# A change to a kernel

A Trainium2 kernel in Tile for eight cores. Each change is traced through the code before it is run; then its result is given, and at the end why.

## The inputs

From the reference program:

~~~python
kernel_name = 'mk_conv_preact_d4_conv_nchw256_f1c7cb'
~~~

The reference program's inputs, by name, type and shape, before any split over the cores:

~~~text
x: bfloat16 [4, 256, 56, 56]
L0_conv_reduce_w: bfloat16 [64, 256]
L0_conv_reduce_b: bfloat16 [64]
L0_conv_span_w: bfloat16 [784, 64]
L0_conv_span_b: bfloat16 [784]
L1_conv_w1: bfloat16 [256, 256, 3, 3]
L1_conv_g1: bfloat16 [256]
L1_conv_b1: bfloat16 [256]
L1_conv_rm1: bfloat16 [256]
L1_conv_rv1: bfloat16 [256]
L1_conv_w2: bfloat16 [256, 256, 3, 3]
L1_conv_g2: bfloat16 [256]
L1_conv_b2: bfloat16 [256]
L1_conv_rm2: bfloat16 [256]
L1_conv_rv2: bfloat16 [256]
L2_conv_w1: bfloat16 [64, 256]
L2_conv_bn1_gamma: bfloat16 [64]
L2_conv_bn1_beta: bfloat16 [64]
L2_conv_bn1_mean: bfloat16 [64]
L2_conv_bn1_var: bfloat16 [64]
L2_conv_w2: bfloat16 [784, 64]
L2_conv_b2: bfloat16 [784]
L2_conv_bn2_gamma: bfloat16 [256]
L2_conv_bn2_beta: bfloat16 [256]
L2_conv_bn2_mean: bfloat16 [256]
L2_conv_bn2_var: bfloat16 [256]
L3_conv_W: bfloat16 [256, 256]
L3_conv_b: bfloat16 [256]
~~~

## The kernel

This version passes the check below.

~~~python
import numpy as np
import ml_dtypes
import concourse.bass as bass
from concourse import mybir
from concourse.libnrt import PhysicalAddress, get_dma_mask_from_physical, logical_to_physical_core_id
BF = mybir.dt.bfloat16
F32 = mybir.dt.float32
ACT = mybir.ActivationFunctionType
OP = mybir.AluOpType
AX = mybir.AxisListType.X
POOL = mybir.EngineType.Pool
GROUPS = [list(range(8))]
H = W = 56
R = 28
NPX = R * W
def input_shard_spec():
    return {"x": (("core_a", "core_b"), None, None, None)}
def _tables():
    bf = ml_dtypes.bfloat16
    p = np.arange(128)
    cf = np.zeros((128, 130), np.float32)
    cf[:, 0] = (p // 16) % 2 == 0
    cf[:, 1] = (p // 16) % 2 == 1
    cf[:, 2:130] = (p[:, None] // 8 == p[None, :] // 8) / (8.0 * H * W)
    core = np.zeros((8, 128, 2), np.float32)
    for r in range(8):
        core[r, :, 0] = r % 2
        core[r, :, 1] = 1 - r % 2
    ident = np.eye(128, dtype=np.float32).astype(bf)
    k = np.arange(56)
    ang = 2 * np.pi * ((k[:, None] * k[None, :]) % 56) / 56
    cs = np.zeros((120, 112), np.float32)
    for e in range(2):
        cs[64 * e:64 * e + 56] = np.concatenate([np.cos(ang), np.sin(ang)], 1)
    cs = cs.astype(bf)
    rows = np.zeros((2, 128, 28), np.float32)
    for s in range(2):
        for e in range(2):
            y = np.concatenate([2 * np.arange(14) + e + 28 * s, 2 * np.arange(14) + e + 28 * (1 - s)])
            rows[s, 32 * e:32 * e + 28] = np.cos(ang[y, 28 * s:28 * s + 28])
            rows[s, 64 + 32 * e:64 + 32 * e + 28] = -np.sin(ang[y, 28 * s:28 * s + 28])
    return cf, core, ident, cs, rows.astype(bf)
def _phys(logical):
    return logical_to_physical_core_id(logical, 0, trn_type="TRN2")
def _route(arm, logical):
    ph = _phys(logical)
    pa = PhysicalAddress.from_phys(ph)
    return dict(pid=pa.pnc, routing_id=pa.rid, dma_engine_mask=get_dma_mask_from_physical(int(arm) % 128, ph))
def kernel(tc, ins, outs):
    nc = tc.nc
    out = outs[0]
    x = ins["x"]
    t_cf, t_core, t_id, t_cs, t_rows = _tables()
    d_cf = nc.inline_tensor(t_cf, name="tab_cf")
    d_core = nc.inline_tensor(t_core, name="tab_core")
    d_id = nc.inline_tensor(t_id, name="tab_id")
    d_cs = nc.inline_tensor(t_cs, name="tab_cs")
    d_rows = nc.inline_tensor(t_rows, name="tab_rows")
    pid = nc.sync.partition_id()
    half = pid % 2
    with (
        tc.sbuf_pool(name="keep", bufs=1) as kp,
        tc.sbuf_pool(name="tmp", bufs=3) as tp,
        tc.psum_pool(name="ps", bufs=1) as pp,
    ):
        def psum_tr():
            return pp.tile([128, 1024], BF, name="tr", tag="pb", bufs=2)
        def psum_a():
            return pp.tile([128, 2, 512], F32, name="pa", tag="pa", bufs=3)
        def psum_b():
            return pp.tile([128, 512], F32, name="pb", tag="pb", bufs=2)
        xres = kp.tile([128, 2, NPX], BF, name="xres")
        for ct in range(2):
            xc = x[0, 128 * ct:128 * ct + 128, :, :].rearrange("c h w -> c (h w)")
            nc.sync.dma_start(out=xres[:, ct, :], in_=xc[:, bass.ds(half * NPX, NPX)])
        xh0 = kp.tile([128, 2, 6 * W], BF, name="xh0")
        nc.scalar.dma_start(out=xh0[:], in_=x[0, :, 25:31, :].rearrange("(t p) h w -> p t (h w)", p=128))
        ident = kp.tile([128, 128], BF, name="ident")
        nc.scalar.dma_start(out=ident[:], in_=d_id[:, :])
        core = kp.tile([128, 2], F32, name="core")
        nc.sync.dma_start(out=core[:], in_=d_core[bass.ds(pid, 1), :, :].rearrange("o p f -> (o p) f"))
        cf = kp.tile([128, 130], F32, name="cf")
        sm, tmk = core[:, 0:1], core[:, 1:2]
        me, mo = cf[:, 0:1], cf[:, 1:2]
        warm = kp.tile([128, 1], F32, name="warm")
        nc.vector.memset(warm[:], 1.0)
        nc.scalar.activation(out=warm[:], in_=warm[:], func=ACT.Sqrt)
        def load_inv(pre, red, span, bias):
            r = kp.tile([64, 256], BF, name=pre + "_r")
            nc.scalar.dma_start(out=r[:], in_=ins[red][:, :])
            s = kp.tile([98, 8, 64], BF, name=pre + "_s")
            nc.scalar.dma_start(out=s[:], in_=ins[span][:, :].rearrange("(t p) c -> p t c", p=98))
            b = kp.tile([65, 784], BF, name=pre + "_b", tag="span_b")
            nc.scalar.dma_start(out=b[64:65, :], in_=ins[bias][:].rearrange("(o c) -> o c", o=1))
            T = kp.tile([128, 16, 136], BF, name=pre + "_T", tag="inv_T")
            nc.vector.memset(T[:], 0.0)
            rT = kp.tile([128, 2, 64], BF, name=pre + "_rT")
            return dict(r=r, s=s, b=b, T=T, rT=rT)
        def prep_inv(d):
            ps = psum_tr()
            for ct in range(2):
                nc.tensor.transpose(ps[:, 64 * ct:64 * ct + 64], d["r"][:, 128 * ct:128 * ct + 128], ident[0:64, 0:64])
            nc.vector.tensor_copy(out=d["rT"][:].rearrange("p a b -> p (a b)"), in_=ps[:, 0:128])
            ps2 = psum_tr()
            for t in range(8):
                nc.tensor.transpose(ps2[0:64, 98 * t:98 * t + 98], d["s"][:, t, :], ident[0:98, 0:98])
            Tv = d["T"][:, :, 21:21 + 98].rearrange("p g (y x) -> p g y x", x=14)
            for t in range(2):
                gs = slice(8 * t, 8 * t + 8)
                nc.vector.tensor_copy(out=Tv[0:64, gs, :, 0:7], in_=ps2[0:64, 392 * t:392 * t + 392].rearrange("p (g y x) -> p g y x", y=7, x=7))
                nc.vector.tensor_copy(out=Tv[64:65, gs, :, 0:7], in_=d["b"][64:65, 392 * t:392 * t + 392].rearrange("p (g y x) -> p g y x", y=7, x=7))
        i0 = load_inv("L0", "L0_conv_reduce_w", "L0_conv_span_w", "L0_conv_span_b")
        nc.sync.dma_start(out=cf[:], in_=d_cf[:, :])
        rb0 = kp.tile([64, 1], BF, name="rb0")
        nc.sync.dma_start(out=rb0[:], in_=ins["L0_conv_reduce_b"][:].rearrange("(c o) -> c o", o=1))
        xn = kp.tile([128, 2, 34, 62], BF, name="xn")
        for ct in range(2):
            nc.gpsimd.memset(xn[:, ct, :, 0:3], 0.0)
            nc.gpsimd.memset(xn[:, ct, :, 59:62], 0.0)
        h65 = kp.tile([128, NPX], BF, name="h65")
        nc.vector.memset(h65[64:128, :], 0.0)
        nc.vector.memset(h65[64:65, :], 1.0)
        cs = kp.tile([120, 112], BF, name="cs")
        rows = kp.tile([128, 28], BF, name="rows")
        w3T = kp.tile([128, 2, 256], BF, name="w3T")
        ones = kp.tile([128, 120], BF, name="ones")
        mimg = kp.tile([120, 32], BF, name="mimg")
        rowsx = xn[:].rearrange("p a b c -> p (a b c)")[:, 0:3584].rearrange("p (a b) -> p a b", b=128)
        mid = kp.tile([128, 4 * 8 * 784], BF, name="mid")
        wT = [mid[:, 4608 * i:4608 * i + 4608].rearrange("p (c t o) -> p c t o", c=2, t=9) for i in range(2)]
        x1n = mid[:, 9216:12928].rearrange("p (c h w) -> p c h w", c=2, w=58)
        h1 = mid[:, 12928:16408].rearrange("p (c h w) -> p c h w", c=2, w=58)
        wraw = [mid[:, 16408 + 2304 * i:16408 + 2304 * i + 2304].rearrange("p (a b) -> p a b", b=9) for i in range(2)]
        w3 = mid[:, 22584:23096].rearrange("p (a b) -> p a b", a=2)
        nc.vector.memset(mid[:, 22584:], 0.0)
        for ct in range(2):
            for t in (x1n, h1):
                nc.gpsimd.memset(t[:, ct, :, 0:1], 0.0)
                nc.gpsimd.memset(t[:, ct, :, 57:58], 0.0)
        def conv_weights(i, wr, act):
            k = 0
            for ot in range(2):
                for ct in range(2):
                    for t0, n in ((0, 8), (8, 1)):
                        ps = psum_tr()
                        for t in range(n):
                            nc.tensor.transpose(ps[:, 128 * t:128 * t + 128], wr[ot][:, 128 * ct:128 * ct + 128, t0 + t], ident[:])
                        e = nc.scalar.copy if k in act else nc.vector.tensor_copy
                        k += 1
                        e(out=wT[i][:, ct, t0:t0 + n, 128 * ot:128 * ot + 128], in_=ps[:, 0:128 * n].rearrange("p (t o) -> p t o", o=128))
        def load_conv_weights(wn, wr):
            for ot in range(2):
                (nc.scalar if ot else nc.sync).dma_start(out=wr[ot].rearrange("p a b -> p (a b)"),
                                   in_=ins[wn][128 * ot:128 * ot + 128, :, :, :].rearrange("o c h w -> o (c h w)"))
        def exchange(parts, name):
            with tc.collective(replica_groups=GROUPS, shared_outs=[p[0] for p in parts], sems=len(parts), alternate_barrier_sems=True) as cc:
                for arm in tc.SwitchCoreId([POOL], n=128):
                    to = _route(arm, arm.logical ^ 1)
                    assert bin(to["dma_engine_mask"]).count("1") == 16
                    for sem, (dst, src) in zip(cc.sems, parts):
                        cc.remote_dma(dst, src(arm.logical % 2), remote_sem=sem, **to)
                for sem, (dst, src) in zip(cc.sems, parts):
                    cc.wait_inc(sem, 16, acquire=[dst])
        def coeffs(mine, theirs):
            g = psum_b()
            nc.tensor.matmul(g[:, 0:4], cf[:, 2:130], mine, start=True, stop=False)
            nc.tensor.matmul(g[:, 0:4], cf[:, 2:130], theirs, start=False, stop=True)
            gv = g[:, 0:4].rearrange("p (a b) -> p a b", b=2)
            ab = tp.tile([128, 2, 6], F32, name="ab")
            sq = tp.tile([128, 2, 2], F32, name="sq")
            nc.scalar.activation(out=sq[:, :, 0], in_=gv[:, :, 0], func=ACT.Square)
            nc.vector.scalar_tensor_tensor(out=sq[:, :, 1], in0=gv[:, :, 1], scalar=1e-5, in1=sq[:, :, 0], op0=OP.add, op1=OP.subtract)
            nc.scalar.activation(out=sq[:, :, 1], in_=sq[:, :, 1], func=ACT.Sqrt)
            nc.vector.reciprocal(out=ab[:, :, 0], in_=sq[:, :, 1])
            nc.vector.scalar_tensor_tensor(out=ab[:, :, 1], in0=gv[:, :, 0], scalar=-1.0, in1=ab[:, :, 0], op0=OP.mult, op1=OP.mult)
            return ab
        def halo_coeffs(ab):
            nc.vector.tensor_scalar(out=ab[:, :, 2:4], in0=ab[:, :, 0:2], scalar1=sm, scalar2=None, op0=OP.mult)
            nc.vector.tensor_scalar(out=ab[:, :, 4:6], in0=ab[:, :, 0:2], scalar1=tmk, scalar2=None, op0=OP.mult)
        def affine(dst, src, ab, ct, k):
            nc.vector.tensor_scalar(out=dst, in0=src, scalar1=ab[:, ct, k:k + 1], scalar2=ab[:, ct, k + 1:k + 2], op0=OP.mult, op1=OP.add)
        def img(t, ct, r0, n):
            return t[:, ct, r0 * W:(r0 + n) * W].rearrange("p (h w) -> p h w", w=W)
        def normalize(dst, p0, ab, nh, top, bot, pieces):
            for r0, n in pieces:
                for ct in range(2):
                    affine(dst[:, ct, nh + r0:nh + r0 + n, p0:p0 + W], img(xres, ct, r0, n), ab, ct, 0)
            halo_coeffs(ab)
            for ct in range(2):
                affine(dst[:, ct, 0:nh, p0:p0 + W], top(ct), ab, ct, 2)
                affine(dst[:, ct, nh + R:, p0:p0 + W], bot(ct), ab, ct, 4)
        sums = [kp.tile([128, 2, 2], F32, name=f"sums{i}") for i in range(4)]
        theirs = [kp.tile([128, 6], F32, name=f"theirs{i}") for i in range(4)]
        def flat4(t):
            return t[:].rearrange("p a b -> p (a b)")
        for ct in range(2):
            junk = mid[:, 4608:4608 + 1568]
            nc.vector.tensor_scalar(out=junk, in0=xres[:, ct, :], scalar1=1.0, scalar2=0.0, op0=OP.mult, op1=OP.add, accum_out=sums[0][:, ct, 0:1])
            junk = mid[:, 4608 + 1568 * (ct + 1):4608 + 1568 * (ct + 2)] if ct == 0 else mid[:, 21016:21016 + 1568]
            nc.scalar.activation(out=junk, in_=xres[:, ct, :], func=ACT.Square, accum_out=sums[0][:, ct, 1:2])
        exchange([(theirs[0][:, 0:4], lambda s: flat4(sums[0]))], "x0")
        load_conv_weights("L1_conv_w1", wraw)
        prep_inv(i0)
        conv_weights(0, wraw, (0, 3, 4, 7))
        ab = coeffs(flat4(sums[0]), theirs[0][:, 0:4])
        normalize(xn, 3, ab, 3, lambda ct: img(xh0, ct, 0, 3), lambda ct: img(xh0, ct, 3, 3), ((0, R),))
        def involution(ip, d, hfun, epilogue, acc, dve):
            xT = ip.tile([124, 17, 256], BF, name="xT", tag="xT")
            k = 0
            for p0, n in ((2, 4), (6, 4), (10, 4), (14, 3), (0, 2)):
                ps = psum_tr()
                for i in range(n):
                    for ct in range(2):
                        nc.tensor.transpose(ps[0:124, 256 * i + 128 * ct:256 * i + 128 * ct + 128],
                                            xn[:, ct, 2 * (p0 + i):2 * (p0 + i) + 2, :].rearrange("p a b -> p (a b)"), ident[:])
                e = (nc.scalar.copy, nc.vector.tensor_copy)[k % 2]
                k += 1
                e(out=xT[:, p0:p0 + n, :].rearrange("p a b -> p (a b)"), in_=ps[0:124, 0:256 * n])
            Xp = ip.tile([112, 7, 14, 256], BF, name="Xp", tag="Xp")
            k = 0
            for bx in range(7):
                for yi in range(8):
                    q = (nc.sync, nc.gpsimd)[k % 2]
                    k += 1
                    s0 = (yi % 2) * 62 + 8 * bx
                    q.dma_start(out=Xp[14 * yi:14 * yi + 14, bx, :, :], in_=xT[s0:s0 + 14, yi // 2:yi // 2 + 14, :])
            for c in range(4):
                ps = psum_b()
                for ct in range(2):
                    nc.tensor.matmul(ps[0:64, 0:392], d["rT"][:, ct, :], xn[:, ct, 3 + 7 * c:10 + 7 * c, 3:59], start=(ct == 0), stop=(ct == 1))
                hfun(h65[0:64, 392 * c:392 * c + 392], ps[0:64, 0:392])
            hv = h65[:].rearrange("p (by po bx xo) -> p po xo by bx", by=14, po=2, bx=7)
            A = [ip.tile([112, 98, 128], BF, name=f"A{ct}", tag=f"A{ct}") for ct in range(2)]
            cnt = [0]
            late = []
            nc.vector.memset(acc[:], 0.0)
            def gen(g):
                for po in range(2):
                    ps = psum_a()
                    for xo in range(8):
                        w0 = 21 - (14 * po + xo)
                        nc.tensor.matmul(ps[0:112, xo // 4, 98 * (xo % 4):98 * (xo % 4) + 98], d["T"][:, g, w0:w0 + 112], hv[:, po, xo, :, :], start=True, stop=True)
                    e = nc.vector.tensor_copy if cnt[0] % 9 in dve else nc.scalar.copy
                    cnt[0] += 1
                    c0 = 16 * (g % 8) + 8 * po
                    e(out=A[g // 8][:, :, c0:c0 + 8].rearrange("p n (b q) -> p n b q", b=2), in_=ps[0:112, :, 0:392].rearrange("p b (q n) -> p n b q", q=4))
            def main(bx, ct):
                ps = psum_b()
                pv = ps[:, 0:448].rearrange("p (b c) -> p b c", c=32)
                for by in range(14):
                    for st in range(4):
                        nc.tensor.matmul(pv[32 * st:32 * st + 32, by, :], Xp[:, bx, by, 128 * ct + 32 * st:128 * ct + 32 * st + 32],
                                         A[ct][:, 7 * by + bx, 32 * st:32 * st + 32], start=True, stop=True)
                r = xres[:, ct, :].rearrange("p (h w) -> p h w", w=W)[:, :, 8 * bx:8 * bx + 8]
                epilogue(bx, ct, pv[:, :, 0:16], pv[:, :, 16:32], r)
                while late:
                    late.pop(0)()
                if bx in (1, 3, 5, 6):
                    b0 = bx - bx % 2
                    v = xres[:, ct, :].rearrange("p (h w) -> p h w", w=W)[:, :, 8 * b0:8 * bx + 8]
                    def square():
                        t3 = tp.tile([128, 28, 16], BF, name="et3")
                        nc.scalar.activation(out=t3[:, :, 0:8 * (bx - b0 + 1)], in_=v, func=ACT.Square, accum_out=acc[:, ct, 1, b0 // 2:b0 // 2 + 1])
                    late.append(square)
            for g in range(8):
                gen(g)
            for i in range(8):
                gen(8 + i)
                if i:
                    main(i - 1, 0)
            for bx in range(7):
                main(bx, 1)
            while late:
                late.pop(0)()
        def rows8(t):
            return t[:].rearrange("p b (o x) -> p (b o) x", x=8)
        with tc.sbuf_pool(name="inv", bufs=1) as ip:
            def h0(o, i):
                nc.scalar.activation(out=o, in_=i, func=ACT.Identity, bias=rb0[:, 0:1], scale=1.0)
            acc1 = kp.tile([128, 2, 2, 7], F32, name="acc1")
            def ep0(bx, ct, pe, po, r):
                t = tp.tile([128, 14, 16], F32, name="et")
                nc.scalar.activation(out=t[:], in_=pe, func=ACT.Identity, scale=me)
                t2 = tp.tile([128, 14, 16], BF, name="et2")
                nc.vector.scalar_tensor_tensor(out=t2[:], in0=po, scalar=mo, in1=t[:], op0=OP.mult, op1=OP.add, accum_out=acc1[:, ct, 0, bx:bx + 1])
                nc.vector.tensor_tensor(out=r, in0=rows8(t2), in1=r, op=OP.add)
            involution(ip, i0, h0, ep0, acc1, (1, 3, 5, 7))
            def finish_stats(i, acc, carry):
                nc.vector.tensor_reduce(out=flat4(sums[i]), in_=acc, op=OP.add, axis=AX)
                if carry is not None:
                    nc.vector.tensor_tensor(out=sums[i][:, :, 0], in0=sums[i][:, :, 0], in1=carry[:, :, 0], op=OP.add)
            halo = kp.tile([128, 2, 3 * W], BF, name="halo")
            def halo_parts(nh):
                n = nh * W
                return [(halo[:, ct, 0:n], lambda s, ct=ct: xres[:, ct, 0:n] if s else xres[:, ct, NPX - n:NPX]) for ct in range(2)]
            finish_stats(1, acc1[:].rearrange("p a b c -> p (a b) c"), sums[0])
            exchange(halo_parts(2) + [(theirs[1][:, 0:4], lambda s: flat4(sums[1]))], "x1")
            ab = coeffs(flat4(sums[1]), theirs[1][:, 0:4])
            hr = lambda ct: img(halo, ct, 0, 2)
            normalize(x1n, 1, ab, 2, hr, hr, ((0, 16), (16, 12)))
            names = ["L1_conv_g1", "L1_conv_g2", "L2_conv_bn1_gamma", "L2_conv_bn2_gamma",
                     "L1_conv_b1", "L1_conv_b2", "L2_conv_bn1_beta", "L2_conv_bn2_beta",
                     "L1_conv_rm1", "L1_conv_rm2", "L2_conv_bn1_mean", "L2_conv_bn2_mean",
                     "L1_conv_rv1", "L1_conv_rv2", "L2_conv_bn1_var", "L2_conv_bn2_var", "L3_conv_b"]
            NP_ = len(names)
            prow = kp.tile([NP_, 256], BF, name="prow")
            nc.gpsimd.memset(prow[:], 0.0)
            for i, n in enumerate(names):
                L = ins[n].shape[0]
                nc.gpsimd.dma_start(out=prow[i:i + 1, 0:L], in_=ins[n][:].rearrange("(o c) -> o c", o=1))
            par = kp.tile([128, 2, NP_], F32, name="par")
            psp = psum_tr()
            for ct in range(2):
                nc.tensor.transpose(psp[:, 32 * ct:32 * ct + NP_], prow[:, 128 * ct:128 * ct + 128], ident[0:NP_, 0:NP_])
            nc.vector.tensor_copy(out=par[:], in_=psp[:, 0:64].rearrange("p (a b) -> p a b", b=32)[:, :, 0:NP_])
            bn = kp.tile([128, 2, 2, 4], F32, name="bn")
            bt = kp.tile([128, 2, 4], F32, name="bt")
            nc.vector.tensor_scalar(out=bt[:], in0=par[:, :, 12:16], scalar1=1e-5, scalar2=None, op0=OP.add)
            nc.scalar.activation(out=bt[:], in_=bt[:], func=ACT.Sqrt)
            nc.vector.reciprocal(out=bt[:], in_=bt[:])
            nc.vector.tensor_tensor(out=bn[:, :, 0, :], in0=bt[:], in1=par[:, :, 0:4], op=OP.mult)
            nc.vector.tensor_tensor(out=bt[:], in0=par[:, :, 8:12], in1=bn[:, :, 0, :], op=OP.mult)
            nc.vector.tensor_tensor(out=bn[:, :, 1, :], in0=par[:, :, 4:8], in1=bt[:], op=OP.subtract)
            bn4e = kp.tile([128, 2, 2], F32, name="bn4e")
            nc.vector.tensor_scalar(out=bn4e[:, :, 0], in0=bn[:, :, 0, 3], scalar1=me, scalar2=None, op0=OP.mult)
            nc.vector.tensor_scalar(out=bn4e[:, :, 1], in0=bn[:, :, 0, 3], scalar1=mo, scalar2=None, op0=OP.mult)
            def scale(k, ct):
                return bn[:, ct, 0, k:k + 1]
            def shift(k, ct):
                return bn[:, ct, 1, k:k + 1]
            wr2 = ip.tile([128, 2, 256, 9], BF, name="wr2", tag="A0")
            wr2 = [wr2[:, ot, :, :] for ot in range(2)]
            load_conv_weights("L1_conv_w2", wr2)
            conv_weights(1, wr2, range(8))
            def conv(ps, src, w, r0, n, mt):
                k = 0
                for ct in range(2):
                    for ky in range(3):
                        for kx in range(3):
                            nc.tensor.matmul(ps[:, mt, 0:n * W], w[:, ct, 3 * ky + kx, 128 * mt:128 * mt + 128],
                                             src[:, ct, r0 + ky:r0 + ky + n, kx:kx + W], start=(k == 0), stop=(k == 17))
                            k += 1
                return ps[:, mt, 0:n * W].rearrange("p (h w) -> p h w", w=W)
            for r0, n in ((8, 8), (16, 7), (0, 8), (23, 7)):
                ps = psum_a()
                for mt in range(2):
                    v = conv(ps, x1n, wT[0], r0, n, mt)
                    nc.scalar.activation(out=h1[:, mt, r0:r0 + n, 1:57], in_=v, func=ACT.Relu, scale=scale(0, mt), bias=shift(0, mt))
                    if r0 == 0:
                        nc.vector.tensor_scalar(out=h1[:, mt, 0, 1:57], in0=h1[:, mt, 0, 1:57], scalar1=sm, scalar2=None, op0=OP.mult)
                    if r0 == 23:
                        nc.vector.tensor_scalar(out=h1[:, mt, 29, 1:57], in0=h1[:, mt, 29, 1:57], scalar1=tmk, scalar2=None, op0=OP.mult)
            acc2 = kp.tile([128, 2, 2, 4], F32, name="acc2")
            for i, c in enumerate((1, 0, 3, 2)):
                ps = psum_a()
                for mt in range(2):
                    v = conv(ps, h1, wT[1], 7 * c, 7, mt)
                    t = tp.tile([128, 392], BF, name="ct_")
                    nc.vector.scalar_tensor_tensor(out=t[:].rearrange("p (h w) -> p h w", w=W), in0=v, scalar=scale(1, mt),
                                                   in1=x1n[:, mt, 2 + 7 * c:9 + 7 * c, 1:57], op0=OP.mult, op1=OP.add)
                    t2 = tp.tile([128, 392], BF, name="ct2_")
                    nc.scalar.activation(out=t2[:], in_=t[:], func=ACT.Relu, bias=shift(1, mt), scale=1.0, accum_out=acc2[:, mt, 0, c:c + 1])
                    r = xres[:, mt, 392 * c:392 * c + 392]
                    nc.vector.tensor_tensor(out=r, in0=r, in1=t2[:], op=OP.add)
                    t3 = tp.tile([128, 392], BF, name="ct3_")
                    nc.scalar.activation(out=t3[:], in_=r, func=ACT.Square, accum_out=acc2[:, mt, 1, c:c + 1])
            nc.scalar.dma_start(out=cs[:], in_=d_cs[:, :])
            nc.sync.dma_start(out=rows[:], in_=d_rows[bass.ds(half, 1), :, :].rearrange("o p f -> (o p) f"))
            nc.scalar.dma_start(out=w3[:], in_=ins["L3_conv_W"][:, :].rearrange("(t p) c -> p t c", p=128))
            nc.gpsimd.memset(ones[:], 1.0)
            nc.gpsimd.memset(mimg[:, 28:32], 0.0)
            ps = psum_tr()
            for ct in range(2):
                for ot in range(2):
                    nc.tensor.transpose(ps[:, 256 * ct + 128 * ot:256 * ct + 128 * ot + 128], w3[:, ot, 128 * ct:128 * ct + 128], ident[:])
            nc.vector.tensor_copy(out=w3T[:].rearrange("p a b -> p (a b)"), in_=ps[:, 0:512])
            i2 = load_inv("L2", "L2_conv_w1", "L2_conv_w2", "L2_conv_b2")
            prep_inv(i2)
            finish_stats(2, acc2[:].rearrange("p a b c -> p (a b) c"), sums[1])
            exchange(halo_parts(3) + [(theirs[2][:, 0:4], lambda s: flat4(sums[2]))], "x2")
            ab = coeffs(flat4(sums[2]), theirs[2][:, 0:4])
            hr3 = lambda ct: img(halo, ct, 0, 3)
            normalize(xn, 3, ab, 3, hr3, hr3, ((0, R),))
            def h2(o, i):
                nc.scalar.activation(out=o, in_=i, func=ACT.Relu, scale=scale(2, 0)[0:64], bias=shift(2, 0)[0:64])
            acc3 = kp.tile([128, 2, 2, 7], F32, name="acc3")
            def ep2(bx, ct, pe, po, r):
                t = tp.tile([128, 14, 16], F32, name="et")
                nc.scalar.activation(out=t[:], in_=pe, func=ACT.Identity, scale=bn4e[:, ct, 0:1], bias=shift(3, ct))
                t2 = tp.tile([128, 14, 16], BF, name="et2")
                nc.vector.scalar_tensor_tensor(out=t2[:], in0=po, scalar=bn4e[:, ct, 1:2], in1=t[:], op0=OP.mult, op1=OP.add)
                nc.vector.scalar_tensor_tensor(out=r, in0=rows8(t2), scalar=0.0, in1=r, op0=OP.max, op1=OP.add, accum_out=acc3[:, ct, 0, bx:bx + 1])
            involution(ip, i2, h2, ep2, acc3, (1, 3, 5, 7))
            nc.gpsimd.tensor_copy(out=rowsx, in_=rows[:].unsqueeze(2).to_broadcast([128, 28, 128]))
        with tc.sbuf_pool(name="fin", bufs=1) as fp:
            mine = fp.tile([128, 6], F32, name="f_mine")
            nc.vector.tensor_reduce(out=mine[:, 0:4], in_=acc3[:].rearrange("p a b c -> p (a b) c"), op=OP.add, axis=AX)
            nc.vector.tensor_scalar(out=mine[:, 4:6], in0=xres[:, :, 0], scalar1=tmk, scalar2=None, op0=OP.mult)
            exchange([(theirs[3][:, 0:6], lambda s: mine[:, 0:6])], "x3")
            ab = coeffs(mine[:, 0:4], theirs[3][:, 0:4])
            av = fp.tile([128, 2, 2], BF, name="av")
            nc.vector.tensor_scalar(out=av[:], in0=ab[:, :, 0:2], scalar1=1.0 / 256, scalar2=None, op0=OP.mult)
            pm = psum_b()
            for ct in range(2):
                nc.tensor.matmul(pm[0:120, 16:17], ones[:], av[:, ct, 1:2], start=(ct == 0), stop=(ct == 1))
            for r in range(R):
                e, m = r % 2, 56 if r % 2 else 64
                for ct in range(2):
                    nc.tensor.matmul(pm[64 * e:64 * e + m, r // 2:r // 2 + 1], xres[:, ct, W * r:W * r + m], av[:, ct, 0:1], start=(ct == 0), stop=(ct == 1))
            mconst = fp.tile([120, 1], F32, name="mconst")
            nc.vector.tensor_copy(out=mconst[:], in_=pm[0:120, 16:17])
            nc.vector.tensor_scalar(out=mimg[:, 0:14], in0=pm[0:120, 0:14], scalar1=mconst[:, 0:1], scalar2=None, op0=OP.add)
            mrem = fp.tile([120, 14], BF, name="mrem")
            exchange([(mrem[:], lambda s: mimg[:, 0:14])], "x4")
            xg = fp.tile([128, 2, NPX], BF, name="xg")
            for ct in range(2):
                affine(xg[:, ct, :], xres[:, ct, :], ab, ct, 0)
            x00 = fp.tile([128, 2], BF, name="x00")
            t0 = fp.tile([128, 2], F32, name="x00t")
            nc.vector.tensor_tensor(out=t0[:], in0=mine[:, 4:6], in1=theirs[3][:, 4:6], op=OP.add)
            nc.vector.tensor_tensor(out=t0[:], in0=t0[:], in1=ab[:, :, 0], op=OP.mult)
            nc.vector.tensor_tensor(out=x00[:], in0=t0[:], in1=ab[:, :, 1], op=OP.add)
            cfv = fp.tile([128, 2], F32, name="cfv")
            for ot in range(2):
                ps = psum_b()
                for ct in range(2):
                    nc.tensor.matmul(ps[:, 0:1], w3T[:, ct, 128 * ot:128 * ot + 128], x00[:, ct:ct + 1], start=(ct == 0), stop=(ct == 1))
                nc.scalar.activation(out=cfv[:, ot:ot + 1], in_=ps[:, 0:1], func=ACT.Sigmoid, bias=par[:, ot, 16:17], scale=1.0)
            nc.vector.tensor_copy(out=mimg[:, 14:28], in_=mrem[:])
            pt = psum_b()
            for t in range(2):
                for e in range(2):
                    p0, p1 = 64 * e, 64 * e + 56
                    nc.tensor.matmul(pt[64 * t + 32 * e:64 * t + 32 * e + 32, 0:56], mimg[p0:p1, 0:32], cs[p0:p1, 56 * t:56 * t + 56], start=True, stop=True)
            t1 = fp.tile([128, 56], BF, name="t1")
            nc.vector.tensor_copy(out=t1[:], in_=pt[:, 0:56])
            fin = fp.tile([128, 2 * NPX], BF, name="fin")
            chunks = ((0, 5), (5, 7), (12, 8), (20, 8))
            with tc.collective(replica_groups=GROUPS, shared_outs=[mid[:]], sems=4, alternate_barrier_sems=True) as cc:
                parts = []
                for c, (r0, n) in enumerate(chunks):
                    f = n * W
                    ps = psum_a()
                    for u in range(n):
                        nc.tensor.matmul(ps[:, 0, W * u:W * u + W], rowsx[:, r0 + u, :], t1[:], start=True, stop=True)
                    mine_c = fin[:, 2 * W * r0:2 * W * (r0 + n)]
                    all_c = mid[:, 16 * W * r0:16 * W * (r0 + n)].rearrange("p (r f) -> p r f", r=8)
                    parts.append((mine_c, all_c))
                    for ct in range(2):
                        sl = slice(W * r0, W * (r0 + n))
                        t = tp.tile([128, 448], BF, name="ft_")
                        nc.scalar.activation(out=t[:, 0:f], in_=ps[:, 0, 0:f], func=ACT.Identity, bias=cfv[:, ct:ct + 1], scale=1.0)
                        t2 = tp.tile([128, 448], BF, name="ft2_")
                        nc.vector.tensor_tensor(out=t2[:, 0:f], in0=t[:, 0:f], in1=xg[:, ct, sl], op=OP.mult)
                        nc.vector.tensor_tensor(out=mine_c[:, f * ct:f * ct + f], in0=t2[:, 0:f], in1=xres[:, ct, sl], op=OP.add)
                    for arm in tc.SwitchCoreId([POOL], n=128):
                        rank = arm.logical % 8
                        if rank:
                            cc.remote_dma(all_c[:, rank, :], mine_c, remote_sem=cc.sems[c], **_route(arm, arm.logical - rank))
                        else:
                            if c == 0:
                                cc.wait_entry_barrier(synchronizes=[mid[:]])
                            k = sum(bin(_route(_phys(arm.logical + k), arm.logical)["dma_engine_mask"]).count("1") for k in range(1, 8))
                            cc.wait_inc(cc.sems[c], k, acquire=[all_c[:, 1:8, :]])
                def store(c, r, src, q):
                    r0, n = chunks[c]
                    q.dma_start(out=out[r // 2, :, R * (r % 2) + r0:R * (r % 2) + r0 + n, :].rearrange("(t p) h w -> p t (h w)", p=128),
                                in_=src.rearrange("p (t f) -> p t f", t=2))
                for c in range(4):
                    store(c, 0, parts[c][0], (nc.sync, nc.sync, nc.scalar, nc.scalar)[c])
                for c in range(4):
                    for r in range(1, 8):
                        store(c, r, parts[c][1][:, r, :], (nc.sync, nc.scalar)[r % 2])
~~~

## The check

Each version is built for the chip and then run in the instruction-level simulator with its race detector on. The run must end, and the outputs must be finite and agree with the reference within bounds. A version can fail by a data race, a semaphore race, a deadlock, NaN or inf, wrong values, a read of memory that it has not written, or a refusal by the build. The simulator fills memory that was never written with NaN and refuses most reads of bytes that still belong to an earlier tile. Tile gives a tile its slot at its first write; tiles of one tag take their slots in the order in which the code first writes them, while other ready work may be reordered; a deadlock over slots is found when the kernel is built.

## Change 1, to the kernel above

~~~diff
--- before.py
+++ after.py
@@ -73,13 +73,13 @@
         for ct in range(2):
             xc = x[0, 128 * ct:128 * ct + 128, :, :].rearrange("c h w -> c (h w)")
             nc.sync.dma_start(out=xres[:, ct, :], in_=xc[:, bass.ds(half * NPX, NPX)])
-        xh0 = kp.tile([128, 2, 6 * W], BF, name="xh0")
-        nc.scalar.dma_start(out=xh0[:], in_=x[0, :, 25:31, :].rearrange("(t p) h w -> p t (h w)", p=128))
         ident = kp.tile([128, 128], BF, name="ident")
         nc.scalar.dma_start(out=ident[:], in_=d_id[:, :])
+        cf = kp.tile([128, 130], F32, name="cf")
+        nc.scalar.dma_start(out=cf[:], in_=d_cf[:, :])
         core = kp.tile([128, 2], F32, name="core")
         nc.sync.dma_start(out=core[:], in_=d_core[bass.ds(pid, 1), :, :].rearrange("o p f -> (o p) f"))
-        cf = kp.tile([128, 130], F32, name="cf")
+        xh0 = kp.tile([128, 2, 6 * W], BF, name="xh0")
         sm, tmk = core[:, 0:1], core[:, 1:2]
         me, mo = cf[:, 0:1], cf[:, 1:2]
         warm = kp.tile([128, 1], F32, name="warm")
@@ -89,7 +89,7 @@
             r = kp.tile([64, 256], BF, name=pre + "_r")
             nc.scalar.dma_start(out=r[:], in_=ins[red][:, :])
             s = kp.tile([98, 8, 64], BF, name=pre + "_s")
-            nc.scalar.dma_start(out=s[:], in_=ins[span][:, :].rearrange("(t p) c -> p t c", p=98))
+            nc.sync.dma_start(out=s[:], in_=ins[span][:, :].rearrange("(t p) c -> p t c", p=98))
             b = kp.tile([65, 784], BF, name=pre + "_b", tag="span_b")
             nc.scalar.dma_start(out=b[64:65, :], in_=ins[bias][:].rearrange("(o c) -> o c", o=1))
             T = kp.tile([128, 16, 136], BF, name=pre + "_T", tag="inv_T")
@@ -110,7 +110,7 @@
                 nc.vector.tensor_copy(out=Tv[0:64, gs, :, 0:7], in_=ps2[0:64, 392 * t:392 * t + 392].rearrange("p (g y x) -> p g y x", y=7, x=7))
                 nc.vector.tensor_copy(out=Tv[64:65, gs, :, 0:7], in_=d["b"][64:65, 392 * t:392 * t + 392].rearrange("p (g y x) -> p g y x", y=7, x=7))
         i0 = load_inv("L0", "L0_conv_reduce_w", "L0_conv_span_w", "L0_conv_span_b")
-        nc.sync.dma_start(out=cf[:], in_=d_cf[:, :])
+        nc.sync.dma_start(out=xh0[:], in_=x[0, :, 25:31, :].rearrange("(t p) h w -> p t (h w)", p=128))
         rb0 = kp.tile([64, 1], BF, name="rb0")
         nc.sync.dma_start(out=rb0[:], in_=ins["L0_conv_reduce_b"][:].rearrange("(c o) -> c o", o=1))
         xn = kp.tile([128, 2, 34, 62], BF, name="xn")
@@ -137,21 +137,19 @@
             for t in (x1n, h1):
                 nc.gpsimd.memset(t[:, ct, :, 0:1], 0.0)
                 nc.gpsimd.memset(t[:, ct, :, 57:58], 0.0)
-        def conv_weights(i, wr, act):
+        def conv_weights(i, ot, wr, act):
             k = 0
-            for ot in range(2):
-                for ct in range(2):
-                    for t0, n in ((0, 8), (8, 1)):
-                        ps = psum_tr()
-                        for t in range(n):
-                            nc.tensor.transpose(ps[:, 128 * t:128 * t + 128], wr[ot][:, 128 * ct:128 * ct + 128, t0 + t], ident[:])
-                        e = nc.scalar.copy if k in act else nc.vector.tensor_copy
-                        k += 1
-                        e(out=wT[i][:, ct, t0:t0 + n, 128 * ot:128 * ot + 128], in_=ps[:, 0:128 * n].rearrange("p (t o) -> p t o", o=128))
-        def load_conv_weights(wn, wr):
-            for ot in range(2):
-                (nc.scalar if ot else nc.sync).dma_start(out=wr[ot].rearrange("p a b -> p (a b)"),
-                                   in_=ins[wn][128 * ot:128 * ot + 128, :, :, :].rearrange("o c h w -> o (c h w)"))
+            for ct in range(2):
+                for t0, n in ((0, 8), (8, 1)):
+                    ps = psum_tr()
+                    for t in range(n):
+                        nc.tensor.transpose(ps[:, 128 * t:128 * t + 128], wr[:, 128 * ct:128 * ct + 128, t0 + t], ident[:])
+                    e = nc.scalar.copy if k in act else nc.vector.tensor_copy
+                    k += 1
+                    e(out=wT[i][:, ct, t0:t0 + n, 128 * ot:128 * ot + 128], in_=ps[:, 0:128 * n].rearrange("p (t o) -> p t o", o=128))
+        def load_conv_weights(i, ot, wr, q):
+            q.dma_start(out=wr.rearrange("p a b -> p (a b)"),
+                        in_=ins[("L1_conv_w1", "L1_conv_w2")[i]][128 * ot:128 * ot + 128, :, :, :].rearrange("o c h w -> o (c h w)"))
         def exchange(parts, name):
             with tc.collective(replica_groups=GROUPS, shared_outs=[p[0] for p in parts], sems=len(parts), alternate_barrier_sems=True) as cc:
                 for arm in tc.SwitchCoreId([POOL], n=128):
@@ -199,11 +197,11 @@
             junk = mid[:, 4608 + 1568 * (ct + 1):4608 + 1568 * (ct + 2)] if ct == 0 else mid[:, 21016:21016 + 1568]
             nc.scalar.activation(out=junk, in_=xres[:, ct, :], func=ACT.Square, accum_out=sums[0][:, ct, 1:2])
         exchange([(theirs[0][:, 0:4], lambda s: flat4(sums[0]))], "x0")
-        load_conv_weights("L1_conv_w1", wraw)
+        load_conv_weights(0, 0, wraw[0], nc.sync)
         prep_inv(i0)
-        conv_weights(0, wraw, (0, 3, 4, 7))
         ab = coeffs(flat4(sums[0]), theirs[0][:, 0:4])
         normalize(xn, 3, ab, 3, lambda ct: img(xh0, ct, 0, 3), lambda ct: img(xh0, ct, 3, 3), ((0, R),))
+        conv_weights(0, 0, wraw[0], range(4))
         def involution(ip, d, hfun, epilogue, acc, dve):
             xT = ip.tile([124, 17, 256], BF, name="xT", tag="xT")
             k = 0
@@ -244,46 +242,48 @@
                     cnt[0] += 1
                     c0 = 16 * (g % 8) + 8 * po
                     e(out=A[g // 8][:, :, c0:c0 + 8].rearrange("p n (b q) -> p n b q", b=2), in_=ps[0:112, :, 0:392].rearrange("p b (q n) -> p n b q", q=4))
-            def main(bx, ct):
-                ps = psum_b()
-                pv = ps[:, 0:448].rearrange("p (b c) -> p b c", c=32)
+            def main(b0, ct):
+                nb = min(2, 7 - b0)
+                ps = psum_a()
+                h = 112 * nb
+                pv = ps[:, :, 0:2 * h].rearrange("p k (e b o u x) -> p k b e o u x", e=2, b=7, o=2, u=nb)
                 for by in range(14):
-                    for st in range(4):
-                        nc.tensor.matmul(pv[32 * st:32 * st + 32, by, :], Xp[:, bx, by, 128 * ct + 32 * st:128 * ct + 32 * st + 32],
-                                         A[ct][:, 7 * by + bx, 32 * st:32 * st + 32], start=True, stop=True)
-                r = xres[:, ct, :].rearrange("p (h w) -> p h w", w=W)[:, :, 8 * bx:8 * bx + 8]
-                epilogue(bx, ct, pv[:, :, 0:16], pv[:, :, 16:32], r)
+                    for u in range(nb):
+                        for st in range(4):
+                            nc.tensor.matmul(pv[32 * st:32 * st + 32, by // 7, by % 7, :, :, u, :], Xp[:, b0 + u, by, 128 * ct + 32 * st:128 * ct + 32 * st + 32],
+                                             A[ct][:, 7 * by + b0 + u, 32 * st:32 * st + 32].rearrange("p (e o x) -> p e o x", e=2, o=2), start=True, stop=True)
+                r = xres[:, ct, :].rearrange("p (h w) -> p h w", w=W)[:, :, 8 * b0:8 * b0 + 8 * nb]
+                epilogue(b0 // 2, ct, ps[:, :, 0:h], ps[:, :, h:2 * h], r, 2 * h)
                 while late:
                     late.pop(0)()
-                if bx in (1, 3, 5, 6):
-                    b0 = bx - bx % 2
-                    v = xres[:, ct, :].rearrange("p (h w) -> p h w", w=W)[:, :, 8 * b0:8 * bx + 8]
-                    def square():
-                        t3 = tp.tile([128, 28, 16], BF, name="et3")
-                        nc.scalar.activation(out=t3[:, :, 0:8 * (bx - b0 + 1)], in_=v, func=ACT.Square, accum_out=acc[:, ct, 1, b0 // 2:b0 // 2 + 1])
-                    late.append(square)
+                def square():
+                    t3 = tp.tile([128, 28, 16], BF, name="et3", tag="junk")
+                    nc.scalar.activation(out=t3[:, :, 0:8 * nb], in_=r, func=ACT.Square, accum_out=acc[:, ct, 1, b0 // 2:b0 // 2 + 1])
+                late.append(square)
             for g in range(8):
                 gen(g)
             for i in range(8):
                 gen(8 + i)
-                if i:
+                if i % 2:
                     main(i - 1, 0)
-            for bx in range(7):
-                main(bx, 1)
+            for i in range(4):
+                main(2 * i, 1)
             while late:
                 late.pop(0)()
-        def rows8(t):
-            return t[:].rearrange("p b (o x) -> p (b o) x", x=8)
+        def as_rows(t, f):
+            return t[:, 0:f].rearrange("p (h w) -> p h w", h=28)
+        def halves(t, f):
+            return t[:, 0:f].rearrange("p (k f) -> p k f", k=2)
         with tc.sbuf_pool(name="inv", bufs=1) as ip:
             def h0(o, i):
                 nc.scalar.activation(out=o, in_=i, func=ACT.Identity, bias=rb0[:, 0:1], scale=1.0)
-            acc1 = kp.tile([128, 2, 2, 7], F32, name="acc1")
-            def ep0(bx, ct, pe, po, r):
-                t = tp.tile([128, 14, 16], F32, name="et")
-                nc.scalar.activation(out=t[:], in_=pe, func=ACT.Identity, scale=me)
-                t2 = tp.tile([128, 14, 16], BF, name="et2")
-                nc.vector.scalar_tensor_tensor(out=t2[:], in0=po, scalar=mo, in1=t[:], op0=OP.mult, op1=OP.add, accum_out=acc1[:, ct, 0, bx:bx + 1])
-                nc.vector.tensor_tensor(out=r, in0=rows8(t2), in1=r, op=OP.add)
+            acc1 = kp.tile([128, 2, 2, 4], F32, name="acc1")
+            def ep0(k, ct, pe, po, r, f):
+                t = tp.tile([128, 448], F32, name="et")
+                nc.scalar.activation(out=halves(t, f), in_=pe, func=ACT.Identity, scale=me)
+                t2 = tp.tile([128, 448], BF, name="et2", tag="b1")
+                nc.vector.scalar_tensor_tensor(out=halves(t2, f), in0=po, scalar=mo, in1=halves(t, f), op0=OP.mult, op1=OP.add, accum_out=acc1[:, ct, 0, k:k + 1])
+                nc.vector.tensor_tensor(out=r, in0=as_rows(t2, f), in1=r, op=OP.add)
             involution(ip, i0, h0, ep0, acc1, (1, 3, 5, 7))
             def finish_stats(i, acc, carry):
                 nc.vector.tensor_reduce(out=flat4(sums[i]), in_=acc, op=OP.add, axis=AX)
@@ -293,9 +293,12 @@
             def halo_parts(nh):
                 n = nh * W
                 return [(halo[:, ct, 0:n], lambda s, ct=ct: xres[:, ct, 0:n] if s else xres[:, ct, NPX - n:NPX]) for ct in range(2)]
+            wr2 = ip.tile([128, 3, 256, 9], BF, name="wr2", tag="A0")
+            load_conv_weights(0, 1, wr2[:, 0, :, :], nc.sync)
             finish_stats(1, acc1[:].rearrange("p a b c -> p (a b) c"), sums[0])
             exchange(halo_parts(2) + [(theirs[1][:, 0:4], lambda s: flat4(sums[1]))], "x1")
             ab = coeffs(flat4(sums[1]), theirs[1][:, 0:4])
+            conv_weights(0, 1, wr2[:, 0, :, :], range(4))
             hr = lambda ct: img(halo, ct, 0, 2)
             normalize(x1n, 1, ab, 2, hr, hr, ((0, 16), (16, 12)))
             names = ["L1_conv_g1", "L1_conv_g2", "L2_conv_bn1_gamma", "L2_conv_bn2_gamma",
@@ -307,7 +310,7 @@
             nc.gpsimd.memset(prow[:], 0.0)
             for i, n in enumerate(names):
                 L = ins[n].shape[0]
-                nc.gpsimd.dma_start(out=prow[i:i + 1, 0:L], in_=ins[n][:].rearrange("(o c) -> o c", o=1))
+                nc.sync.dma_start(out=prow[i:i + 1, 0:L], in_=ins[n][:].rearrange("(o c) -> o c", o=1))
             par = kp.tile([128, 2, NP_], F32, name="par")
             psp = psum_tr()
             for ct in range(2):
@@ -328,10 +331,9 @@
                 return bn[:, ct, 0, k:k + 1]
             def shift(k, ct):
                 return bn[:, ct, 1, k:k + 1]
-            wr2 = ip.tile([128, 2, 256, 9], BF, name="wr2", tag="A0")
-            wr2 = [wr2[:, ot, :, :] for ot in range(2)]
-            load_conv_weights("L1_conv_w2", wr2)
-            conv_weights(1, wr2, range(8))
+            for k, (i, ot) in enumerate(((1, 0), (1, 1))):
+                load_conv_weights(i, ot, wr2[:, k + 1, :, :], nc.scalar)
+                conv_weights(i, ot, wr2[:, k + 1, :, :], (0, 3))
             def conv(ps, src, w, r0, n, mt):
                 k = 0
                 for ct in range(2):
@@ -355,15 +357,15 @@
                 ps = psum_a()
                 for mt in range(2):
                     v = conv(ps, h1, wT[1], 7 * c, 7, mt)
-                    t = tp.tile([128, 392], BF, name="ct_")
-                    nc.vector.scalar_tensor_tensor(out=t[:].rearrange("p (h w) -> p h w", w=W), in0=v, scalar=scale(1, mt),
+                    t = tp.tile([128, 448], BF, name="ct_", tag="b1")[:, 0:392]
+                    nc.vector.scalar_tensor_tensor(out=t.rearrange("p (h w) -> p h w", w=W), in0=v, scalar=scale(1, mt),
                                                    in1=x1n[:, mt, 2 + 7 * c:9 + 7 * c, 1:57], op0=OP.mult, op1=OP.add)
-                    t2 = tp.tile([128, 392], BF, name="ct2_")
-                    nc.scalar.activation(out=t2[:], in_=t[:], func=ACT.Relu, bias=shift(1, mt), scale=1.0, accum_out=acc2[:, mt, 0, c:c + 1])
+                    t2 = tp.tile([128, 448], BF, name="ct2_", tag="b2")[:, 0:392]
+                    nc.scalar.activation(out=t2, in_=t, func=ACT.Relu, bias=shift(1, mt), scale=1.0, accum_out=acc2[:, mt, 0, c:c + 1])
                     r = xres[:, mt, 392 * c:392 * c + 392]
-                    nc.vector.tensor_tensor(out=r, in0=r, in1=t2[:], op=OP.add)
-                    t3 = tp.tile([128, 392], BF, name="ct3_")
-                    nc.scalar.activation(out=t3[:], in_=r, func=ACT.Square, accum_out=acc2[:, mt, 1, c:c + 1])
+                    nc.vector.tensor_tensor(out=r, in0=r, in1=t2, op=OP.add)
+                    t3 = tp.tile([128, 448], BF, name="ct3_", tag="junk")[:, 0:392]
+                    nc.scalar.activation(out=t3, in_=r, func=ACT.Square, accum_out=acc2[:, mt, 1, c:c + 1])
             nc.scalar.dma_start(out=cs[:], in_=d_cs[:, :])
             nc.sync.dma_start(out=rows[:], in_=d_rows[bass.ds(half, 1), :, :].rearrange("o p f -> (o p) f"))
             nc.scalar.dma_start(out=w3[:], in_=ins["L3_conv_W"][:, :].rearrange("(t p) c -> p t c", p=128))
@@ -383,13 +385,13 @@
             normalize(xn, 3, ab, 3, hr3, hr3, ((0, R),))
             def h2(o, i):
                 nc.scalar.activation(out=o, in_=i, func=ACT.Relu, scale=scale(2, 0)[0:64], bias=shift(2, 0)[0:64])
-            acc3 = kp.tile([128, 2, 2, 7], F32, name="acc3")
-            def ep2(bx, ct, pe, po, r):
-                t = tp.tile([128, 14, 16], F32, name="et")
-                nc.scalar.activation(out=t[:], in_=pe, func=ACT.Identity, scale=bn4e[:, ct, 0:1], bias=shift(3, ct))
-                t2 = tp.tile([128, 14, 16], BF, name="et2")
-                nc.vector.scalar_tensor_tensor(out=t2[:], in0=po, scalar=bn4e[:, ct, 1:2], in1=t[:], op0=OP.mult, op1=OP.add)
-                nc.vector.scalar_tensor_tensor(out=r, in0=rows8(t2), scalar=0.0, in1=r, op0=OP.max, op1=OP.add, accum_out=acc3[:, ct, 0, bx:bx + 1])
+            acc3 = kp.tile([128, 2, 2, 4], F32, name="acc3")
+            def ep2(k, ct, pe, po, r, f):
+                t = tp.tile([128, 448], F32, name="et")
+                nc.scalar.activation(out=halves(t, f), in_=pe, func=ACT.Identity, scale=bn4e[:, ct, 0:1], bias=shift(3, ct))
+                t2 = tp.tile([128, 448], BF, name="et2", tag="b1")
+                nc.vector.scalar_tensor_tensor(out=halves(t2, f), in0=po, scalar=bn4e[:, ct, 1:2], in1=halves(t, f), op0=OP.mult, op1=OP.add)
+                nc.vector.scalar_tensor_tensor(out=r, in0=as_rows(t2, f), scalar=0.0, in1=r, op0=OP.max, op1=OP.add, accum_out=acc3[:, ct, 0, k:k + 1])
             involution(ip, i2, h2, ep2, acc3, (1, 3, 5, 7))
             nc.gpsimd.tensor_copy(out=rowsx, in_=rows[:].unsqueeze(2).to_broadcast([128, 28, 128]))
         with tc.sbuf_pool(name="fin", bufs=1) as fp:
@@ -448,9 +450,9 @@
                     parts.append((mine_c, all_c))
                     for ct in range(2):
                         sl = slice(W * r0, W * (r0 + n))
-                        t = tp.tile([128, 448], BF, name="ft_")
+                        t = tp.tile([128, 448], BF, name="ft_", tag="b1")
                         nc.scalar.activation(out=t[:, 0:f], in_=ps[:, 0, 0:f], func=ACT.Identity, bias=cfv[:, ct:ct + 1], scale=1.0)
-                        t2 = tp.tile([128, 448], BF, name="ft2_")
+                        t2 = tp.tile([128, 448], BF, name="ft2_", tag="b2")
                         nc.vector.tensor_tensor(out=t2[:, 0:f], in0=t[:, 0:f], in1=xg[:, ct, sl], op=OP.mult)
                         nc.vector.tensor_tensor(out=mine_c[:, f * ct:f * ct + f], in0=t2[:, 0:f], in1=xres[:, ct, sl], op=OP.add)
                     for arm in tc.SwitchCoreId([POOL], n=128):
~~~

### Trace

1. Hunks in order.
 - Loads: `cf` moves to the scalar queue beside `ident`; `xh0` moves to sync after `load_inv`; the span load `s` moves to sync.
 - `conv_weights` and `load_conv_weights` now handle one `ot` each and take one raw buffer.
 - Before involution 0, only `wraw[0]` is loaded, and its transposes move after `normalize`.
 - `main` handles two `bx` in a two-bank `psum_a` tile; `acc1` and `acc3` shrink to 4 columns; the epilogues take flat views; `et3`, `et2`, `ct_`, `ct2_`, `ct3_`, `ft_`, `ft2_` share tags `b1`, `b2`, `junk`.
 - `wr2` grows to `[128, 3, 256, 9]` under tag `A0`. Its slice 0 takes `ot` 1 of the first conv, loaded before exchange x1.
 - `prow` loads move to sync; `L1_conv_w2` loads move to scalar.

2. Are `cf` and `xh0` written before use? `me, mo = cf[:, 0:1]...` are only views. `nc.scalar.dma_start(out=cf[:]...)` precedes `coeffs`, the first reader. `xh0` is written right after `load_inv`, before the first `normalize`. Tile's semaphores follow the tiles across queues, so both close.

3. PSUM layout in `main`. For `b0` = 0, 2, 4, `nb` = 2 and `h` = 224, so `2*h` = 448 fp32 per bank, under 512. For `b0` = 6, `nb` = 1 and `2*h` = 224. The pattern `(e b o u x)` gives 2·7·2·nb·x = 224·nb, so x = 8. Each matmul writes `[32, e, o, x]`, 32 columns, with rhs `A[...]` split as e 2, o 2, x 8. In `gen`, a group's 16 columns are `8*po + xo`, and a strip of 32 holds two groups, so e is group parity and o is `po`. This agrees with the old `pv[:, :, 0:16]` and `[16:32]` halves.

4. Does the epilogue land on the right pixels? `ps[:, :, 0:h]` reads (k, b, o, u, x): row 14k + 2b + o, column 8u + x. `as_rows(t2, f)` splits f = 448 into 28 × 16, or 224 into 28 × 8, and `r` is 28 × `8*nb`. These match. `acc[:, ct, 0, k]` uses k = 0..3 of 4, and `acc` is zeroed first. Only `po` is a PSUM tensor input of the vector instruction; `halves(t, f)` is in SBUF.

5. Are the strips' `start=True` matmuls destructive? By the Trainium skill's PSUM page, `first_mm` clears bits rather than data over a bank and the quadrants written. Nothing here accumulates, so earlier columns of the same bank keep their values.

6. Schedule of `main`: at i = 1, 3, 5, 7 it runs with b0 = 0, 2, 4, 6 for ct 0, after groups 0..7 filled `A0`. The ct 1 calls come after group 15. `square` closes over `main`'s own `nb`, `r` and `b0`, separate for every call. PSUM is 3 × 2 + 2 = 8 banks, unchanged.

7. Slots. `wr2` takes 3·256·9·2 = 13824 bytes, below `A0`'s 98·128·2 = 25088. Its first write waits for `main(6, 0)`, the last reader of `A[0]`; its last readers are the transposes of `conv_weights(1, 1, ...)`, before involution 2 writes `A0`. No cycle appears. Every tile under `b1` and `b2`, and under `junk`, is 448 bf16, 896 bytes, with three buffers; each reader closely follows its writer.

8. Weight coverage: `wT[0]` gets ot 0 from `wraw[0]` and ot 1 from `wr2[:, 0]`; `wT[1]` gets both from slices 1 and 2. Both are complete before `conv` reads them.

9. What did the removed load of `wraw[1]` also do? `wraw[1]` is `mid[:, 18712:21016]`. Listing local writers of `mid` now:
 - `wT` 0:9216.
 - `x1n` 9216:12928 and `h1` 12928:16408, edge columns by memset and the rest by compute.
 - `wraw[0]` 16408:18712.
 - Scalar `junk` 21016:22584 for ct 1.
 - `memset(mid[:, 22584:], 0.0)` up to 25088.

 The range 18712:21016 has no local writer left. Before, the list had no gap at all.

10. Is that gap read? The last loop stores `parts[c][1][:, r, :]` for r = 1..7, and no core test encloses it. Chunk 3 has r0 = 20, n = 8, so `all_c` is `mid[:, 17920:25088]`, with 896 elements per rank. Slot 1 is 18816:19712, slot 2 is 19712:20608, slot 3 is 20608:21504. The stores with c = 3 and r = 1, 2, 3 therefore read 18816:21016.

11. Could remote data fill it? Core 0 receives slots 1..7: `remote_dma(all_c[:, rank, :], mine_c, ...)` goes to `arm.logical - rank`, rank 0 of the group, followed by `wait_inc(..., acquire=[all_c[:, 1:8, :]])`. Cores 1 to 7 only send. Nothing arrives in their `mid`, yet they run the same stores. Their slots 1 to 3 of chunk 3 thus read bytes never written. `mid` sits in the one-buffer pool `keep` under its own tag, so no other tile's write supplies those bytes. The deliberate `memset` of the tail and the `junk` at exactly 21016 previously filled the remaining spans around `wraw`.

12. Remaining places: `prow` rows are zeroed by `nc.gpsimd.memset` before the sync loads, and Tile orders the pair. Moving `conv_weights(0, 0, ...)` after `normalize` leaves `wT[0]` at 0:4608, clear of every `junk` range. No second fault appears.

13. Weighing: layout, slots and the new PSUM use hold up. The gap in `mid` is certain on every schedule on cores 1 to 7 and is met in the final stores. The expected failure is a read of memory never written; the same bytes carry NaN, so a NaN report would be the alternative appearance of this one fault.

Verdict before the run: it reads memory that it has not written, or goes out of bounds (chance of passing: 8 in 100).

### Result

The version read memory that it had not written, or went out of bounds.

~~~text
concourse.bass_interp.WorkerFailure: Worker process crashed during simulation: 2 (exit code 1), 3 (exit code 1), 4 (exit code 1), 5 (exit code 1), 6 (exit code 1), 7 (exit code 1), 8 (exit code 1)
Worker 2 raised RuntimeError: Attempt to read data for sbuf tensor mid_143 (id: 25) accessed memory that's uninitialized
(The other workers' errors are in this exception's `raised`, and on stderr.)
~~~

## Trying a fix

Steps 9 to 11 found this fault. The message's `mid_143` is `mid`; workers 2 to 8 are likely cores 1 to 7, which receive nothing in `mid`. A repair can give columns 18712:21016 a local write on every core, as the tail's `memset` does.

~~~diff
--- before.py
+++ after.py
@@ -133,4 +133,5 @@
         wraw = [mid[:, 16408 + 2304 * i:16408 + 2304 * i + 2304].rearrange("p (a b) -> p a b", b=9) for i in range(2)]
         w3 = mid[:, 22584:23096].rearrange("p (a b) -> p a b", a=2)
+        nc.vector.memset(mid[:, 18712:21016], 0.0)
         nc.vector.memset(mid[:, 22584:], 0.0)
         for ct in range(2):
~~~

The added `memset` starts where `wraw[0]` ends and stops where the scalar `junk` begins, so the local writers of `mid` again cover 0:25088 before the final stores. It takes no new tile or slot. Core 0's incoming slots stay behind the last collective's barrier, as for the tail's `memset`. The failed read lies in the last stores, so little can hide behind it except wrong values in the new epilogue layout, which step 4 supports. Chance of passing: 93 in 100.

The patched version passed the check.

The run confirms that a local write of the gap ends the report and that the check finds no second fault behind it; the patched version was not run on a chip. The patch only quiets the check: cores 1 to 7 still store values that are no result, now zeros in 18816:21016. Its columns 18712:18816 lie in rank slot 0, which no store reads. The patch adds one `memset`. The other place for a repair would be the unguarded r = 1 to 7 store loop.

## Why change 1 failed

The deciding rule, that a store may not read SBUF never written, comes from the message and the stated check. Before the change the `wraw[1]` load protected these bytes, though its values meant nothing to the stores. On a chip the stores would copy leftover bytes into outputs that hold no result either way, so only the checker objects (not run).

The trace in hindsight. The forecast before the first run was right, and for the real cause. Steps 9 to 11 decided it, and they hold. The crash of seven workers fits step 11's seven sending cores, though that worker 1 is core 0 is inferred. The printed error settles step 13's alternative: the report is an uninitialized read, not a NaN. The pass of the patched version, which only adds a write of that gap, bears this out. No deciding step rested on left-out lines.

To carry over. When a load into scratch carved from one large tile is dropped or redirected, list the remaining writers of every range and compare them with every later read, including unguarded stores on cores that never receive the remote data.
